# A change to a kernel

A Trainium2 kernel in raw Bass. Each change is traced through the code before it is run; then its result is given, and at the end why.

## The inputs

From the reference program:

~~~python
kernel_name = 'mk_macaron_d2_jaxref_r8_6e0142'
~~~

The reference program's inputs, by name, type and shape:

~~~text
L0_attn_x: float32 [8, 256, 128]
L0_attn_ln_gamma: float32 [128]
L0_attn_ln_beta: float32 [128]
L0_attn_w_qkv: float32 [128, 3072]
L0_attn_w_out: float32 [1024, 128]
L0_attn_b_out: float32 [128]
L0_ffn_ew: float32 [6, 3]
L0_ffn_act_w: float32 [6]
L0_ffn_We: float32 [20, 128, 128]
L0_ffn_be: float32 [20, 128]
L0_ffn_Wq: float32 [6, 128, 128]
L0_ffn_Wk: float32 [6, 128, 128]
L0_ffn_Wv: float32 [6, 128, 128]
L0_ffn_Wo: float32 [6, 128, 128]
L0_ffn_ln_g: float32 [128]
L0_ffn_ln_b: float32 [128]
L1_attn_in_proj_w: float32 [512, 128]
L1_attn_conv1d_w: float32 [256, 1, 4]
L1_attn_conv1d_bias: float32 [256]
L1_attn_x_proj_w: float32 [96, 256]
L1_attn_dt_proj_w: float32 [256, 64]
L1_attn_dt_proj_b: float32 [256]
L1_attn_A_log: float32 [256, 16]
L1_attn_D: float32 [256]
L1_attn_conv1db_w: float32 [256, 1, 4]
L1_attn_conv1db_bias: float32 [256]
L1_attn_x_projb_w: float32 [96, 256]
L1_attn_dt_projb_w: float32 [256, 64]
L1_attn_dt_projb_b: float32 [256]
L1_attn_A_b_log: float32 [256, 16]
L1_attn_D_b: float32 [256]
L1_attn_out_proj_w: float32 [128, 256]
L1_attn_fft_conv_w: float32 [512, 512, 5]
L1_attn_fft_conv_b: float32 [512]
L1_ffn_gate_w: float32 [128, 8]
L1_ffn_w1: float32 [8, 128, 64]
L1_ffn_w2: float32 [8, 64, 128]
L1_ffn_w3: float32 [8, 128, 64]
~~~

## The kernel

This version passes the check below. Parts that the changes do not touch are left out, as marked.

~~~python
from contextlib import ExitStack
import numpy as np
import concourse.bass as bass
from concourse import mybir
F32 = mybir.dt.float32
ALU = mybir.AluOpType
ACT = mybir.ActivationFunctionType
AX = mybir.AxisListType
P = 128
D = 128
B, N = 8, 256
TOK = B * N
# ... lines 13 to 62 left out
def norm_phase(k, tag, times=1, affine=None):
    nc = k.nc
    with ExitStack() as ctx:
# ... lines 66 to 80 left out
        def _(dve):
            for r in range(times):
# ... lines 83 to 96 left out
                for t in range(TT):
                    nc.vector.tensor_scalar(y[:, t, :], src[:, t, :], mv[:, t, 0:1], rs[:, t:t + 1],
                                            ALU.subtract, ALU.mult).then_inc(y_done, 1)
# ... lines 100 to 134 left out
def ffn_prepare(k, w):
    nc, d = k.nc, k.d
    with ExitStack() as ctx:
# ... lines 138 to 182 left out
        def _(dve):
            dve.wait_ge(loaded, 16 * len(loads))
            nc.vector.tensor_scalar(ewq[:, :], ew[:, 0, :], float(DH) ** -0.5, None, ALU.mult).then_inc(scaled, 1)
            nc.vector.tensor_copy(w.identb[:, :], k.ident[:, :])
            dve.wait_ge(scaled, 1)
            for c in range(NODES):
                dve.wait_ge(products, c + 1)
                nc.vector.tensor_scalar(w.wq[:, c, :], ps[:, c, 0:D], ewq[:, c:c + 1], None, ALU.mult)
                nc.vector.tensor_scalar(w.wk[:, c, :], ps[:, c, D:2 * D], ew[:, 1, c:c + 1], None, ALU.mult)
                nc.vector.tensor_scalar(w.wv[:, c, :], ps[:, c, 2 * D:3 * D], ew[:, 2, c:c + 1], None, ALU.mult)
                nc.vector.tensor_scalar(w.we[:, c, :], we[:, c, :], ew[:, 0, c:c + 1], None, ALU.mult)
                nc.vector.tensor_scalar(w.wo[:, c, :], wo[:, c, :], aw[:, c:c + 1], None, ALU.mult)
            dve.wait_ge(biases, 1)
            pb = ps[:, 6, 0:4 * NODES].rearrange("p (c e) -> p c e", e=4)
            nc.vector.tensor_tensor(bv[:, :], pb[:, :, 2], ew[:, 2, :], ALU.mult).then_inc(bv_sb, 1)
            nc.vector.tensor_tensor(w.bq[:, :], pb[:, :, 0], ewq[:, :], ALU.mult)
            nc.vector.tensor_tensor(w.bk[:, :], pb[:, :, 1], ew[:, 1, :], ALU.mult)
            nc.vector.tensor_tensor(beq[:, :], be[:, 0, :], ew[:, 0, :], ALU.mult).then_inc(chain, 1)
            dve.wait_ge(bvo_ps, 1)
            nc.vector.tensor_tensor(bvo[:, :], ps[:, 7, 0:NODES], aw[:, :], ALU.mult).then_inc(chain, 1)
# ... lines 203 to 211 left out
        self.two = n % 2
def ffn_item(step, lag):
    return Item(step - lag) if 0 <= step - lag < ITEMS else None
def ffn_phase(k, w, tag):
    nc, d = k.nc, k.d
    with ExitStack() as ctx:
        nodes = [k.xT] + [k.sb(f"{tag}_node{c}", [P, TOK], ctx) for c in range(NODES)]
        qf = k.sb(f"{tag}_qf", [P, 2, 2, N], ctx)
        parts = k.sb(f"{tag}_parts", [P, 2, 6, N], ctx, BF16)
# ... lines 221 to 249 left out
        def _(sp):
            for step in steps:
                f = ffn_item(step, 1)
                if f:
# ... lines 254 to 258 left out
                    sp.dma_start(out.rearrange("t p n -> p t n"), parts[:, f.two, :, :]).then_inc(s["scr_in"], 16)
# ... lines 260 to 279 left out
        def _(pe):
# ... lines 281 to 302 left out
            def queries(f):
# ... lines 304 to 307 left out
                elif f.n:
# ... lines 309 to 314 left out
            def values(m, e, o):
                if o:
                    pe.wait_ge(s["cf_sb"], o.n + 1)
                elif e:
# ... lines 319 to 334 left out
            def context(u):
# ... lines 336 to 341 left out
                elif u.n:
# ... lines 343 to 472 left out
        def _(dve):
# ... lines 474 to 481 left out
            def normalize(o):
# ... lines 483 to 488 left out
                for half in range(2):
                    last = nc.vector.tensor_tensor(
                        cn[:, half, :, :, :], ct[:, :, half, :, 0:DH],
                        rsum[:, :, half, :].rearrange("p g (h o) -> p g h o", o=1).broadcast_to([P, NG, GROUP, DH]),
                        ALU.mult)
# ... lines 494 to 512 left out
        def _(pool):
            def negate(m):
# ... lines 515 to 517 left out
                nc.gpsimd.tensor_scalar(nmx[:, :, :], mx[:, m.two, :, :], -1.0, None, ALU.mult).then_inc(s["nmx_sb"], 1)
# ... lines 519 to 523 left out
                nc.gpsimd.tensor_tensor(mr[:, :, :], nmx[:, :, :], mp[:, :, 0, :], ALU.subtract).then_inc(s["mr_sb"], 1)
# ... lines 525 to 527 left out
                nc.gpsimd.tensor_tensor(mp[:, :, 2, :], mr[:, :, :], mp[:, :, 1, :], ALU.subtract).then_inc(s["mp_sb"], 1)
            def split(f):
# ... lines 530 to 532 left out
                nc.gpsimd.tensor_copy(parts[:, f.two, 0:6:5, :], qf[:, f.two, :, :]).then_inc(s["hi_sb"], 1)
# ... lines 534 to 536 left out
                nc.gpsimd.tensor_tensor(r1[:, :, :], qf[:, f.two, :, :], parts[:, f.two, 0:6:5, :], ALU.subtract)\
                    .then_inc(s["r1_sb"], 1)
                pool.wait_ge(s["r1_sb"], f.n + 1)
                nc.gpsimd.tensor_copy(parts[:, f.two, 1:5:3, :], r1[:, :, :]).then_inc(s["mid_sb"], 1)
                pool.wait_ge(s["mid_sb"], f.n + 1)
                nc.gpsimd.tensor_tensor(parts[:, f.two, 2:4, :], r1[:, :, :], parts[:, f.two, 1:5:3, :], ALU.subtract)\
# ... lines 543 to 554 left out
def ffn_end(k, tag, node, banks):
    nc = k.nc
    with ExitStack() as ctx:
# ... lines 558 to 591 left out
        def _(dve):
# ... lines 593 to 603 left out
            chained(nc.vector.tensor_scalar(gb[:, :, :], gb[:, :, :], 0.5, None, ALU.mult), 2 * TT + 1)
            chained(nc.vector.tensor_tensor(y[:, :, :], y[:, :, :], mv[:, :, 0:1].broadcast_to([P, TT, D]), ALU.subtract),
# ... lines 606 to 608 left out
            chained(nc.vector.tensor_tensor(y[:, :, :], y[:, :, :],
                                            rs[:, :].rearrange("p (t o) -> p t o", o=1).broadcast_to([P, TT, D]), ALU.mult),
                    2 * TT + 4)
            chained(nc.vector.tensor_tensor(y[:, :, :], y[:, :, :], gb[:, 0:1, :].broadcast_to([P, TT, D]), ALU.mult),
# ... lines 613 to 626 left out
        self.two = n % 2
def attn_unit(step, lag):
    return Unit(step - lag) if 0 <= step - lag < UNITS_A else None
def attn_phase(k):
    nc, d = k.nc, k.d
    with ExitStack() as ctx:
# ... lines 633 to 664 left out
        def _(pe):
# ... lines 666 to 672 left out
            def values(f, o):
                if o:
                    pe.wait_ge(s["x_sb"], o.n + 1)
                elif f.n:
# ... lines 677 to 702 left out
            def context(t):
# ... lines 704 to 708 left out
                elif o:
# ... lines 710 to 746 left out
        def _(dve):
            def rotate(f, which):
# ... lines 749 to 751 left out
                for i in range(2):
                    last = nc.vector.tensor_tensor(turned[:, which, i, :, :], proj[:, :, :],
                                                   rope[:, i:i + 1, :].broadcast_to([P, 2, N]), ALU.mult)
# ... lines 755 to 761 left out
            def negate(m, pair):
                dve.wait_ge(s["mx_sb"], 2 * m.n + pair + 1)
                nc.vector.tensor_scalar(nmx[:, m.two, 4 * pair:4 * pair + 4], mx[:, m.two, 4 * pair:4 * pair + 4], -scale,
                                        None, ALU.mult).then_inc(s["nmx_sb"], 1)
# ... lines 766 to 769 left out
            def normalize(m):
                dve.wait_ge(s["rinv_sb"], 2 * m.n + 1)
                for i in range(4):
                    last = nc.vector.tensor_scalar(pr[:, m.two, i, :], pr[:, m.two, i, :], rinv[:, m.two, i:i + 1],
                                                   None, ALU.mult)
# ... lines 775 to 807 left out
        def _(pool):
            def rotate(f, which):
# ... lines 810 to 812 left out
                nc.gpsimd.tensor_tensor(rot[:, f.two, which, 0, :], turned[:, which, 0, 0, :], turned[:, which, 1, 1, :],
                                        ALU.subtract).then_inc(s["rot_sb"], 1)
                nc.gpsimd.tensor_tensor(rot[:, f.two, which, 1, :], turned[:, which, 0, 1, :], turned[:, which, 1, 0, :],
                                        ALU.add).then_inc(s["rot_sb"], 1)
            def normalize(m):
                pool.wait_ge(s["rinv_sb"], 2 * m.n + 2)
                for i in range(4, 8):
                    last = nc.gpsimd.tensor_scalar(pr[:, m.two, i, :], pr[:, m.two, i, :], rinv[:, m.two, i:i + 1],
                                                   None, ALU.mult)
# ... lines 822 to 874 left out
def moe_phase(k, tag):
# ... lines 876 to 878 left out
    with ExitStack() as ctx:
# ... lines 880 to 957 left out
        def _(pool):
# ... lines 959 to 963 left out
            def multiply(t, p):
# ... lines 965 to 967 left out
                nc.gpsimd.tensor_tensor(h[:, p, :], u1[:, p, :], u3[:, p, :], ALU.mult).then_inc(s["h_sb"], 1)
# ... lines 969 to 991 left out
        def _(dve):
# ... lines 993 to 1002 left out
            chained(nc.vector.tensor_tensor(lg[:, :, :], lp, wide(mx[:, :], EXPERTS), ALU.subtract))
# ... lines 1004 to 1006 left out
            chained(nc.vector.tensor_tensor(lg[:, :, :], lg[:, :, :], wide(mx[:, :], EXPERTS), ALU.mult))
# ... lines 1008 to 1014 left out
            chained(nc.vector.tensor_tensor(gate[:, :, :], lg[:, :, :], rest[:, :, :], ALU.subtract))
            def finish(t, p):
# ... lines 1017 to 1019 left out
                nc.vector.scalar_tensor_tensor(xs, yv, 0.5, xs, ALU.mult, ALU.add).then_inc(s["x_sb"], 1)
            def scale(t, p):
# ... lines 1022 to 1026 left out
                for u, a in ((u1, a1), (u3, a3)):
                    last = nc.vector.tensor_tensor(u[:, p, :].rearrange("p (e j) -> p e j", j=HID),
                                                   a[p][:, :].rearrange("p (e j) -> p e j", j=HID), gt, ALU.mult)
                last.then_inc(s["u_sb"], 1)
            def two(pair):
                scale(pair * 2, 0)
                finish(pair * 2 - 2, 0)
                scale(pair * 2 + 1, 1)
                finish(pair * 2 - 1, 1)
            scale(0, 0)
            scale(1, 1)
            two(1)
            with dve.Fori(2, TT // 2) as pair:
                two(pair)
            finish(TT - 2, 0)
            finish(TT - 1, 1)
CH_I, STATE, DT_RANK, TAPS = 256, 16, 64, 4
DC = CH_I // P
FREQ_TAPS = 5
PAD = FREQ_TAPS // 2
EDGE = TAPS - 1
HBUFS = 3
BC_SLOTS = (4, 6)
SG = 4
SU = STATE // SG
XC_CH = 2 * DC
class Seq:
    def __init__(self, b):
        self.b, self.parity, self.third = b, b % 2, b % 3
def mamba_schedule(step):
    seqs = [None, None] + [Seq(b) for b in range(B)] + [None, None]
    for n in range(B + 2):
        step(seqs[n + 2], seqs[n + 1], seqs[n])
def mamba_phase(k):
    nc, d = k.nc, k.d
    with ExitStack() as ctx:
        win = k.sb("mb_win", [P, 2 * CH_I], ctx)
        wc = k.sb("mb_wc", [P, 2, TAPS, CH_I], ctx)
        cvb = k.sb("mb_cvb", [P, 2, DC], ctx)
        xpw = k.sb("mb_xpw", [P, 2, DC, 2, P], ctx)
        dtw = k.sb("mb_dtw", [P, 2, CH_I], ctx)
        dtb = k.sb("mb_dtb", [P, 2, DC], ctx)
        an = k.sb("mb_an", [P, 2, DC, STATE], ctx)
        dp = k.sb("mb_dp", [P, 2, DC], ctx)
        wop = k.sb("mb_wop", [P, DC, D], ctx)
        pick = k.sb("mb_pick", [P, 2 * STATE], ctx)
        sel = k.sb("mb_sel", [P, 2 * STATE, P], ctx, BF16)
        fa = k.sb("mb_fa", [P, 2, 2 * N], ctx)
        gm = k.sb("mb_gm", [P, DC, 3, CH_I], ctx)
        gi = k.sb("mb_gi", [P, XC_CH, 2 * N], ctx)
        cw = k.sb("mb_cw", [P, XC_CH, FREQ_TAPS, 2 * CH_I], ctx)
        cb = k.sb("mb_cb", [P, XC_CH], ctx)
        xb = k.sb("mb_xb", [P, 2, EDGE + N + EDGE], ctx)
        xc = k.sb("mb_xc", [P, 3, 2, DC, N], ctx)
        sz = k.sb("mb_sz", [P, 2, DC, N], ctx)
        bc = k.sb("mb_bc", [P, 2, 2, N], ctx, BF16)
        bcf = k.sb("mb_bcf", [P, N], ctx)
        bcr = k.sb("mb_bcr", [P, N], ctx)
        bct = k.sb("mb_bct", [P, N], ctx, BF16)
        dts = k.sb("mb_dts", [P, N], ctx)
        e = k.sb("mb_e", [P, 2, DC, N], ctx)
        dl = k.sb("mb_dl", [P, 2, 2, DC, N], ctx)
        dx = k.sb("mb_dx", [P, 2, 2, DC, N], ctx)
        da = k.sb("mb_da", [P, 2, DC, SG, N], ctx)
        h = k.sb("mb_h", [P, HBUFS, DC, SG, N], ctx)
        ys = k.sb("mb_ys", [P, 2, DC, N], ctx)
        yr = k.sb("mb_yr", [P, DC, N], ctx)
        xt = k.sb("mb_xt", [P, 2, CH_I], ctx)
        yk = k.sb("mb_yk", [P, DC, 2 * N], ctx)
        fc = k.sb("mb_fc", [P, XC_CH, N + 2 * PAD], ctx)
        fs = yk[:, :, :].rearrange("p c (a n) -> p (c a) n", a=2)
        uk = k.sb("mb_uk", [P, 2, 2 * CH_I], ctx)
        sq = uk
        vv = k.sb("mb_vv", [P, DC, N], ctx)
        nm = k.sb("mb_nm", [P, DC], ctx)
        zo = k.sb("mb_zo", [P, DC], ctx)
        zm = k.sb("mb_zm", [P, DC], ctx)
        st = k.sb("mb_st", [P, DC, 6], ctx)
        mv = k.sb("mb_mv", [P, DC, 2], ctx)
        sd = k.sb("mb_sd", [P, DC], ctx)
        rs = k.sb("mb_rs", [P, DC], ctx)
        b_bank = k.psum("mb_b", [P, SG, N], ctx)
        c_bank = k.psum("mb_c", [P, SG, N], ctx)
        y_bank = k.psum("mb_y", [P, DC, N], ctx)
# ... lines 1111 to 1117 stand in the diff
        s = {n: k.sem(f"mb_{n}", ctx) for n in names}
        block = ctx.enter_context(nc.Block())
        loads = [(win, "win"), (cvb, "cvb"), (xpw, "xpw"), (dtw, "dtw"), (dtb, "dtb"), (an, "alog"), (dp, "dp"),
                 (wop, "wop"), (pick, "pick"), (fa, "fa"), (gm, "gm"), (gi, "gi"), (cw, "cw"), (cb, "cb")]
        UNITS = 2 * SU
        OUT_SLOT = 6
        FREQ = 8
        LOADS = 16 * (len(loads) + 1)
        def since(eng, name, n):
            if n > 0:
                eng.wait_ge(s[name], n)
        @block.sync
        def _(sp):
            for t, n in loads:
                sp.dma_start(t[tuple([slice(None)] * len(t.shape))], d[n]).then_inc(s["loaded"], 16)
            sp.dma_start(wc[:, :, :, :], d["cvr"].partition_broadcast(P)).then_inc(s["loaded"], 16)
        @block.tensor
        def _(pe):
            def project(f, slot):
                if slot in (0, 1):
                    if slot == 0:
                        pe.wait_ge(s["xb_sb"], f.b + 1)
                        since(pe, "sz_sb", f.b)
                    else:
                        pe.wait_ge(s["xc_sb"], 2 * f.b + 1)
                    for c in range(DC):
                        for tap in range(TAPS):
                            at = tap if slot == 0 else 2 * EDGE - tap
                            last = nc.tensor.matmul(w_bank[:, c, :], wc[:, slot, tap, c * P:(c + 1) * P],
                                                    xb[:, f.parity, at:at + N], start=tap == 0, stop=tap == TAPS - 1)
                    last.then_inc(s["x_ps"], 1)
                elif slot == 7:
                    pe.wait_ge(s["u_sb"], 2 * f.b + 2)
                    since(pe, "x_sb", f.b - 1)
                    for c in range(DC):
                        last = nc.tensor.matmul(w_bank[:, c, :], win[:, CH_I + c * P:CH_I + (c + 1) * P],
                                                xb[:, f.parity, EDGE:EDGE + N], start=True, stop=True)
                    last.then_inc(s["z_ps"], 1)
                elif slot in (2, 4):
                    r = (slot - 2) // 2
                    if r == 0:
                        pe.wait_ge(s["xc_sb"], 2 * f.b + 2)
                    else:
                        pe.wait_ge(s["u_sb"], 2 * f.b + 1)
                    for part in range(2):
                        for c in range(DC):
                            last = nc.tensor.matmul(w_bank[:, part, :], xpw[:, r, c, part, :], xc[:, f.third, r, c, :],
                                                    start=c == 0, stop=c == DC - 1)
                    last.then_inc(s["bcdt_ps"], 1)
                elif slot in (3, 5):
                    r = (slot - 3) // 2
                    pe.wait_ge(s["dts_sb"], 2 * f.b + r + 1)
                    for c in range(DC):
                        last = nc.tensor.matmul(w_bank[:, c, :], dtw[:, r, c * P:(c + 1) * P], dts[:, :], start=True, stop=True)
                    last.then_inc(s["u_ps"], 1)
            def frequency(m, slot, half):
                seen = m.b * FREQ
                def turn(n, bank, fn):
                    since(pe, "f_sb", seen + max(n - 1, 0))
                    fn(f_bank[bank]).then_inc(s["f_ps"], 1)
                if slot == 0 and half == 0:
                    def positions(o):
                        for l in range(2):
                            last = nc.tensor.matmul(o[:, l * CH_I:(l + 1) * CH_I], xb[:, m.parity, EDGE + l * P:EDGE + (l + 1) * P],
                                                    win[:, 0:CH_I], start=True, stop=True)
                        return last
                    turn(0, 0, positions)
                elif slot == 0:
                    pe.wait_ge(s["f_sb"], seen + 1)
                    for c in range(DC):
                        def dft_l(o, c=c):
                            for l in range(2):
                                last = nc.tensor.matmul(o[:, :], xt[:, l, c * P:(c + 1) * P], fa[:, l, :], start=l == 0, stop=l == 1)
                            return last
                        turn(1 + c, (1 + c) % 2, dft_l)
                elif slot == 1 and half == 1:
                    pe.wait_ge(s["f_sb"], seen + 3)
                    for part in range(2):
                        def dft_d(o, part=part):
                            for mc in range(DC):
# ... lines 1198 to 1206 left out
                elif slot in (2, 3, 4, 5):
# ... lines 1208 to 1219 left out
                elif slot == 6:
# ... lines 1221 to 1228 left out
                elif slot == 7 and half == 1:
# ... lines 1230 to 1237 left out
            def spread(m, un, which):
                r, g = divmod(un, SU)
                bank, name, read = ((b_bank, "b_ps", "dbu_sb"), (c_bank, "c_ps", "hc_sb"))[which]
                if un == 0:
                    pe.wait_ge(s["bc_sb"], 2 * m.b + 2)
                since(pe, read, DC * (m.b * UNITS + un))
                for i in range(SG):
                    last = nc.tensor.matmul(bank[:, i, :], sel[:, which * STATE + g * SG + i, :], bc[:, m.parity, r, :],
                                            start=True, stop=True)
                last.then_inc(s[name], 1)
            def total(m, un):
                r, g = divmod(un, SU)
                n = m.b * UNITS + un
                pe.wait_ge(s["hs_sb"], DC * (n + 1))
                if g == 0 and r == 0:
                    since(pe, "yr_sb", m.b)
                elif g == 0:
# ... lines 1255 to 1259 left out
            def project_out(o, f, m):
# ... lines 1261 to 1263 left out
                elif m:
                    pe.wait_ge(s["sz_sb"], m.b + 1)
                else:
                    pe.wait_ge(s["x_sb"], o.b)
                for half in range(2):
                    for c in range(DC):
                        last = nc.tensor.matmul(w_bank[:, 0, half * P:(half + 1) * P], ys[:, o.parity, c, half * P:(half + 1) * P],
# ... lines 1271 to 1305 left out
        def _(act):
            def front(f, slot):
                if slot in (0, 1):
                    act.wait_ge(s["x_ps"], 2 * f.b + slot + 1)
                    since(act, "yr_sb", f.b - 2)
# ... lines 1311 to 1313 left out
                    last.then_inc(s["xc_sb"], 1)
                elif slot in (2, 4):
                    r = (slot - 2) // 2
                    act.wait_ge(s["bcdt_ps"], 2 * f.b + r + 1)
                    nc.scalar.activation(bc[:, f.parity, r, :], w_bank[:, 0, :], ACT.Copy).then_inc(s["bc1_sb"], 1)
                    since(act, "bcr_sb", 2 * f.b + r)
                    nc.scalar.activation(bcf[:, :], w_bank[:, 0, :], ACT.Copy).then_inc(s["bcf_sb"], 1)
                    nc.scalar.activation(dts[:, :], w_bank[:, 1, :], ACT.Copy).then_inc(s["dts_sb"], 1)
                elif slot in (3, 5):
                    r = (slot - 3) // 2
                    act.wait_ge(s["u_ps"], 2 * f.b + r + 1)
                    for c in range(DC):
                        last = nc.scalar.activation(dl[:, f.parity, r, c, :], w_bank[:, c, :], ACT.Identity, bias=dtb[:, r, c:c + 1])
                    last.then_inc(s["u_sb"], 1)
                elif slot == 7:
                    act.wait_ge(s["z_ps"], f.b + 1)
                    since(act, "yt_sb", f.b - 1)
                    nc.scalar.activation(sz[:, f.parity, :, :], w_bank[:, :, :], ACT.Silu).then_inc(s["sz_sb"], 1)
            def softplus(f):
                act.wait_ge(s["u_sb"], 2 * f.b + 2)
                since(act, "dl_sb", f.b)
                nc.scalar.activation(e[:, :, :, :], dl[:, f.parity, :, :, :], ACT.Abs).then_inc(s["abs_sb"], 1)
# ... lines 1336 to 1339 left out
            def decay(m, un, chunks=range(DC)):
                r, g = divmod(un, SU)
                if un == 0:
                    act.wait_ge(s["dl_sb"], m.b + 1)
                since(act, "scan_sb", DC * (m.b * UNITS + un - 1))
                for c in chunks:
                    for i in range(SG):
                        n = g * SG + i
                        last = nc.scalar.activation(da[:, un % 2, c, i, 1:N], dl[:, m.parity, r, c, 1:N], ACT.Exp,
                                                    scale=an[:, r, c, n:n + 1])
                if c == DC - 1:
                    last.then_inc(s["da_sb"], 1)
            def frequency(m, slot):
                seen = m.b * FREQ
                if slot == 0:
                    for c in range(DC):
                        act.wait_ge(s["f_ps"], seen + 2 + c)
                        nc.scalar.activation(yk[:, c, :], f_bank[(1 + c) % 2][:, :], ACT.Copy).then_inc(s["f_sb"], 1)
                elif slot == 1:
                    for part in range(2):
                        act.wait_ge(s["f_ps"], seen + 4 + part)
                        nc.scalar.activation(fc[:, part * DC:(part + 1) * DC, PAD:PAD + N],
                                             f_bank[(1 + part) % 2][:, :].rearrange("p (c n) -> p c n", c=DC), ACT.Copy)\
                            .then_inc(s["f_sb"], 1)
                elif slot == 5:
                    act.wait_ge(s["f_ps"], seen + 6)
                    for oc in range(XC_CH):
                        last = nc.scalar.activation(fs[:, oc, :], f_bank[(1 + oc // 2) % 2][:, (oc % 2) * N:(oc % 2 + 1) * N],
                                                    ACT.Silu, bias=cb[:, oc:oc + 1])
                    last.then_inc(s["f_sb"], 1)
                elif slot == 6:
                    act.wait_ge(s["f_ps"], seen + 7)
                    for kc in range(2):
                        last = nc.scalar.activation(uk[:, kc, :], f_bank[(1 + kc) % 2][:, :], ACT.Copy)
                    last.then_inc(s["f_sb"], 1)
                elif slot == 7:
                    act.wait_ge(s["f_ps"], seen + 8)
                    for dc in range(DC):
                        last = nc.scalar.activation(sq[:, dc, :], f_bank[(1 + dc) % 2][:, :], ACT.Square)
                    last.then_inc(s["f_sb"], 1)
            def transposed(m):
                act.wait_ge(s["f_ps"], m.b * FREQ + 1)
                nc.scalar.activation(xt[:, :, :].rearrange("p l c -> p (l c)"), f_bank[0][:, :], ACT.Copy)\
                    .then_inc(s["f_sb"], 1)
            def step(f, m, o):
                if m:
                    transposed(m)
                    decay(m, 0, range(1, DC))
                if o:
                    act.wait_ge(s["sq2_sb"], o.b + 1)
                    nc.scalar.activation(vv[:, :, :], vv[:, :, :], ACT.Sqrt).then_inc(s["v_sb"], 1)
                for slot in range(UNITS):
                    if f and 2 <= slot <= 6:
                        front(f, slot - 1)
                    if f and slot == 0:
                        front(f, 0)
                    if m and slot == 0:
                        frequency(m, 0)
                    if m and slot < UNITS - 1:
                        decay(m, slot + 1)
                    if m and 0 < slot < UNITS - 1:
                        frequency(m, slot)
                    if o and slot == 0:
                        act.wait_ge(s["zo_sb"], o.b + 1)
                        act.wait_ge(s["v_sb"], o.b + 1)
                        for c in range(DC):
                            last = nc.scalar.activation(vv[:, c, :], vv[:, c, :], ACT.Copy, scale=zo[:, c:c + 1])
                        last.then_inc(s["vz_sb"], 1)
                    if o and slot == 2:
                        act.wait_ge(s["mv_sb"], DC * (o.b + 1))
                        nc.scalar.activation(sd[:, :], mv[:, :, 1], ACT.Sqrt, bias=k.eps[:, :]).then_inc(s["sd_sb"], 1)
                    if o and slot == 3:
                        act.wait_ge(s["nm_sb"], o.b + 1)
                        for c in range(DC):
                            last = nc.scalar.activation(vv[:, c, :], vv[:, c, :], ACT.Identity, scale=rs[:, c:c + 1],
                                                        bias=nm[:, c:c + 1])
                        last.then_inc(s["vn_sb"], 1)
                    if f and slot == 6:
                        softplus(f)
                    if f and slot == 7:
                        front(f, 7)
                    if m and slot == 7:
                        frequency(m, 7)
                    if f and slot == 7:
                        decay(f, 0, range(1))
            act.wait_ge(s["loaded"], LOADS)
            nc.scalar.activation(an[:, :, :, :], an[:, :, :, :], ACT.Exp).then_inc(s["an_exp"], 1)
            act.wait_ge(s["consts"], 1)
            act.wait_ge(s["zeroed"], 3)
            mamba_schedule(step)
# ... lines 1430 to 1451 stand in the diff
                                                   e[:, :, :, :].rearrange("p r c n -> p (r c n)"), ALU.max, ALU.add)\
                        .then_inc(s["dl_sb"], 1)
                    dve.wait_ge(s["dl_sb"], f.b + 1)
                    nc.vector.scalar_tensor_tensor(dx[:, f.parity, :, :, :].rearrange("p r c n -> p (r c n)"),
                                                   dl[:, f.parity, :, :, :].rearrange("p r c n -> p (r c n)"), 1.0,
                                                   xc[:, f.third, :, :, :].rearrange("p r c n -> p (r c n)"), ALU.mult, ALU.mult)\
                        .then_inc(s["dx_sb"], 1)
            def scan(m, un):
                r, g = divmod(un, SU)
                n = m.b * UNITS + un + 1
                hb = h[:, (n - 1) % HBUFS, :, :, :]
                if un == 0:
                    dve.wait_ge(s["dx_sb"], m.b + 1)
                dve.wait_ge(s["b_ps"], n)
                since(dve, "y_ps", n - HBUFS)
                for c in range(DC):
                    nc.vector.tensor_tensor(hb[:, c, :, :], b_bank[:, :, :],
                                            dx[:, m.parity, r, c:c + 1, :].broadcast_to([P, SG, N]), ALU.mult)\
                        .then_inc(s["dbu_sb"], 1)
                dve.wait_ge(s["da_sb"], n)
                for c in range(DC):
                    flat = hb[:, c, :, :].rearrange("p i n -> p (i n)")
                    dve.wait_ge(s["dbu_sb"], DC * (n - 1) + c + 1)
                    nc.vector.tensor_tensor_scan(flat, da[:, un % 2, c, :, :].rearrange("p i n -> p (i n)"), flat, 0.0,
                                                 ALU.mult, ALU.add).then_inc(s["scan_sb"], 1)
                dve.wait_ge(s["c_ps"], n)
                for c in range(DC):
                    dve.wait_ge(s["scan_sb"], DC * (n - 1) + c + 1)
                    nc.vector.tensor_tensor(hb[:, c, :, :], hb[:, c, :, :], c_bank[:, :, :], ALU.mult).then_inc(s["hc_sb"], 1)
            def collect(m, r):
                dve.wait_ge(s["y_ps"], m.b * UNITS + (r + 1) * SU)
                if r == 0:
                    since(dve, "o_ps", m.b - 1)
                dst = (ys[:, m.parity, :, :], yr)[r]
                for c in range(DC):
                    last = nc.vector.scalar_tensor_tensor(dst[:, c, :], xc[:, m.third, r, c, :], dp[:, r, c:c + 1],
                                                          y_bank[:, c, :], ALU.mult, ALU.add)
                last.then_inc(s[("yf_sb", "yr_sb")[r]], 1)
            def energy(o):
                dve.wait_ge(s["f_sb"], FREQ * (o.b + 1))
                nc.vector.scalar_tensor_tensor(vv[:, :, :], sq[:, :, 0:N], 1.0, sq[:, :, N:2 * N], ALU.mult, ALU.add).then_inc(s["sq2_sb"], 1)
            def strengths(o):
                n = o.b + 1
                nc.vector.tensor_reduce(zm[:, :], sz[:, o.parity, :, :], AX.X, ALU.max).then_inc(s["zmax"], 1)
                dve.wait_ge(s["zmax"], n)
                since(dve, "vz_sb", n - 1)
                nc.vector.scalar_tensor_tensor(zo[:, :], zm[:, :], -1.0, zm[:, :], ALU.mult, ALU.max).then_inc(s["zo_sb"], 1)
            def spreads(o):
                n = o.b + 1
                dve.wait_ge(s["vz_sb"], n)
                for c in range(DC):
                    nc.vector.bn_stats(st[:, c, :], vv[:, c, :]).then_inc(s["st_sb"], 1)
            def gather(o):
                n = o.b + 1
                yf = ys[:, o.parity, :, :]
                collect(o, 1)
                dve.wait_ge(s["yr_sb"], n)
                nc.vector.scalar_tensor_tensor(yf[:, :, :], yf[:, :, :], 1.0, yr[:, :, ::-1], ALU.mult, ALU.add)\
                    .then_inc(s["ysum_sb"], 1)
                dve.wait_ge(s["ysum_sb"], n)
                nc.vector.scalar_tensor_tensor(yf[:, :, :], yf[:, :, :], 1.0, sz[:, o.parity, :, :], ALU.mult, ALU.mult)\
                    .then_inc(s["ym_sb"], 1)
            def moments(o):
                n = o.b + 1
                yf = ys[:, o.parity, :, :]
                dve.wait_ge(s["st_sb"], DC * n)
                for c in range(DC):
                    nc.vector.bn_aggr(mv[:, c, :], st[:, c, :]).then_inc(s["mv_sb"], 1)
            def combine(o):
                n = o.b + 1
                yf = ys[:, o.parity, :, :]
                dve.wait_ge(s["sd_sb"], n)
                nc.vector.reciprocal(rs[:, :], sd[:, :]).then_inc(s["rs_sb"], 1)
                dve.wait_ge(s["rs_sb"], n)
                dve.wait_ge(s["mv_sb"], DC * n)
                nc.vector.scalar_tensor_tensor(nm[:, :], mv[:, :, 0], -1.0, rs[:, :], ALU.mult, ALU.mult).then_inc(s["nm_sb"], 1)
            def join(o):
                n = o.b + 1
                yf = ys[:, o.parity, :, :]
                dve.wait_ge(s["vn_sb"], n)
                dve.wait_ge(s["ym_sb"], n)
                nc.vector.scalar_tensor_tensor(yf[:, :, :], yf[:, :, :], 1.0, vv[:, :, :], ALU.mult, ALU.add)\
                    .then_inc(s["yt_sb"], 1)
            def add_output(o):
                dve.wait_ge(s["o_ps"], o.b + 1)
                xs = k.x[:, 2 * o.b:2 * o.b + 2, :]
                nc.vector.tensor_tensor(xs, xs, w_bank[:, 0, :].rearrange("p (t e) -> p t e", t=2), ALU.add)\
                    .then_inc(s["x_sb"], 1)
            def step(f, m, o):
                if o:
                    energy(o)
                for slot in range(UNITS):
                    if m and slot == SU + 2:
                        collect(m, 0)
                    if m:
                        scan(m, slot)
                    if o:
                        if slot == 0:
                            strengths(o)
                        elif slot == 1:
                            spreads(o)
                            gather(o)
                            moments(o)
                        elif slot == 2:
                            combine(o)
                        elif slot == 3:
                            join(o)
                        elif slot == OUT_SLOT:
                            add_output(o)
                    if f:
                        front(f, slot)
            nc.vector.memset(da[:, :, :, :, 0:1], 0.0).then_inc(s["zeroed"], 1)
            nc.vector.memset(xb[:, :, :], 0.0).then_inc(s["zeroed"], 1)
            nc.vector.memset(fc[:, :, :], 0.0).then_inc(s["zeroed"], 1)
            dve.wait_ge(s["an_exp"], 1)
            nc.vector.tensor_scalar(an[:, :, :, :], an[:, :, :, :], -1.0, None, ALU.mult).then_inc(s["consts"], 1)
            nc.vector.tensor_copy(sel[:, :, :], pick[:, :].rearrange("p (e o) -> p e o", o=1).broadcast_to([P, 2 * STATE, P]))\
                .then_inc(s["sel_sb"], 1)
            dve.wait_ge(s["loaded"], LOADS)
            nc.vector.tensor_tensor(wc[:, :, :, :].rearrange("p r t c -> p (r t) c"),
                                    wc[:, :, :, :].rearrange("p r t c -> p (r t) c"),
                                    win[:, 0:CH_I].rearrange("p (o c) -> p o c", o=1).broadcast_to([P, 2 * TAPS, CH_I]), ALU.mult)\
                .then_inc(s["wc_sb"], 1)
            mamba_schedule(step)
        @block.gpsimd
        def _(pool):
            def halve(m, un):
                n = m.b * UNITS + un + 1
                hb = h[:, (n - 1) % HBUFS, :, :, :]
                for c in range(DC):
                    pool.wait_ge(s["hc_sb"], DC * (n - 1) + c + 1)
                    nc.gpsimd.tensor_tensor(hb[:, c, 0:2, :], hb[:, c, 0:2, :], hb[:, c, 2:4, :], ALU.add).then_inc(s["half_sb"], 1)
                for c in range(DC):
                    pool.wait_ge(s["half_sb"], DC * (n - 1) + c + 1)
                    nc.gpsimd.tensor_tensor(hb[:, c, 0, :], hb[:, c, 0, :], hb[:, c, 1, :], ALU.add).then_inc(s["hs_sb"], 1)
            def fetch(b):
# ... lines 1588 to 1595 stand in the diff
                        fetch(f.b + 1)
            pool.wait_ge(s["zeroed"], 3)
            fetch(0)
            mamba_schedule(step)
def store_phase(k):
    nc = k.nc
    with ExitStack() as ctx:
        stored = k.sem("stored", ctx)
        block = ctx.enter_context(nc.Block())
        @block.sync
        def _(sp):
            sp.dma_start(k.d["out"], k.x[:, :, :]).then_inc(stored, 16)
            sp.wait_ge(stored, 16)
PHASES = ("ffn1", "attn", "ffn2", "moe1", "mamba", "moe2")
def program(nc, d, phases=PHASES):
    with ExitStack() as ctx:
        k = Kernel(nc, d, ctx)
        gb = k.sb("at_gb", [P, 2])
        load_phase(k, gb)
        weights = ExitStack()
        w = None
        for n, phase in enumerate(phases):
            if phase.startswith("ffn") and w is None:
                w = FfnWeights(k, weights)
                ffn_prepare(k, w)
            if w and not any(p.startswith("ffn") for p in phases[n:]):
                weights.close()
                w = None
            norm_phase(k, f"n{n}", *((2, (gb[:, 0:1], gb[:, 1:2])) if phase == "attn" else ()))
            if phase.startswith("ffn"):
                ffn_phase(k, w, f"f{n}")
            elif phase == "attn":
                attn_phase(k)
            elif phase.startswith("moe"):
                moe_phase(k, f"m{n}")
            else:
                mamba_phase(k)
        store_phase(k)
        weights.close()
def layout(i):
    f = np.float32
    a = {n: np.asarray(v) for n, v in i.items()}
    x = a["L0_attn_x"].reshape(TT, P, D).transpose(1, 0, 2)
    edges = np.array([node_sources(c)[1] for c in range(NODES)])
    we = a["L0_ffn_We"][edges]
    def by_dim(w):
        return w.reshape(NODES, D, HEADS, DH).transpose(1, 0, 3, 2).reshape(D, NODES, D)
    slot = np.arange(P)[:, None]
    wqkv = a["L0_attn_w_qkv"].reshape(D, 3, QUADS, 4, 2, HALF)
    angle = np.arange(N)[:, None] / 10000.0 ** (np.arange(0, DA, 2) / DA)[None, :]
    rope = np.stack([np.tile(np.cos(angle).T, (4, 1)), np.tile(np.sin(angle).T, (4, 1))], 1).astype(f)
    cos2 = np.cos(2 * np.pi * (np.outer(np.arange(N), np.arange(N)) % N) / N)
    sin2 = np.sin(2 * np.pi * (np.outer(np.arange(N), np.arange(N)) % N) / N)
    rows = lambda m: m.reshape(-1, P, m.shape[1]).transpose(1, 0, 2)
    inverse = np.concatenate([np.concatenate([cos2, sin2], 1), np.concatenate([-sin2, cos2], 1)]) / N
    m = {n: a["L1_attn_" + n] for n in ("conv1d_w", "conv1db_w", "conv1d_bias", "conv1db_bias", "x_proj_w", "x_projb_w", "dt_proj_w",
                                        "dt_projb_w", "dt_proj_b", "dt_projb_b", "A_log", "A_b_log", "D", "D_b", "fft_conv_w")}
    def both(forward, backward):
        v = np.stack([m[forward], m[backward]])
        return v.reshape(2, DC, P, *v.shape[2:]).transpose(2, 0, 1, *range(3, v.ndim + 1))
    xpw = np.zeros((P, 2, DC, 2, P), f)
    for r, n in enumerate(("x_proj_w", "x_projb_w")):
        wt = m[n].T.reshape(DC, P, DT_RANK + 2 * STATE).transpose(1, 0, 2)
        for i in range(3):
            xpw[:, r, :, 0, i * 2 * STATE:(i + 1) * 2 * STATE] = wt[:, :, DT_RANK:]
        xpw[:, r, :, 1, :DT_RANK] = wt[:, :, :DT_RANK]
    dtw = np.zeros((P, 2, CH_I), f)
    dtw[:DT_RANK] = np.stack([m["dt_proj_w"].T, m["dt_projb_w"].T], 1)
    w13 = {n: a[f"L1_ffn_{n}"].transpose(1, 0, 2).reshape(D, EXPERTS * HID) for n in ("w1", "w3")}
    return {
        "x": x,
        "ident": np.eye(P, dtype=f),
        "weT": we.transpose(3, 1, 0, 2),
        "weq": we[:, 0].transpose(1, 0, 2),
        "wq": by_dim(a["L0_ffn_Wq"]),
        "wk": by_dim(a["L0_ffn_Wk"]),
        "wv": a["L0_ffn_Wv"].transpose(1, 0, 2),
        "wo": a["L0_ffn_Wo"].transpose(1, 0, 2),
        "be": a["L0_ffn_be"][edges].transpose(2, 1, 0),
        "ew": np.broadcast_to(a["L0_ffn_ew"].T, (P, 3, NODES)),
# ... lines 1676 to 1716 left out
~~~

## The check

Each version is built for the chip and then run in the instruction-level simulator with its race detector on. The run must end, and the outputs must be finite and agree with the reference within bounds. A version can fail by a data race, a semaphore race, a deadlock, NaN or inf, wrong values, a read of memory that it has not written, or a refusal by the build. The simulator fills memory that was never written with NaN and refuses most reads of bytes that still belong to an earlier tile.

## Change 1, to the kernel above

~~~diff
--- before.py
+++ after.py
@@ -1111,7 +1111,7 @@
         f_bank = [k.psum(f"mb_f{i}", [P, 512], ctx) for i in range(2)]
         w_bank = k.psum("mb_w", [P, 2, N], ctx)
         names = ["loaded", "zeroed", "consts", "wc_sb", "an_exp", "sel_sb", "xb_sb",
-                 "x_ps", "z_ps", "sz_sb", "xc_sb", "bcdt_ps", "bc1_sb", "bcf_sb", "dts_sb", "bcr_sb", "bc2_sb",
+                 "x_ps", "z_ps", "sz_sb", "xc_sb", "bcdt_ps", "bc1_sb", "bcf_sb", "dts_sb", "bcr_sb", "bc2_sb", "bc3_sb",
                  "bc_sb", "u_ps", "u_sb", "abs_sb", "exp_sb", "ln_sb", "dl_sb", "dx_sb", "zmax", "zo_sb",
                  "b_ps", "c_ps", "da_sb", "dbu_sb", "scan_sb", "hc_sb", "half_sb", "hs_sb", "y_ps", "yf_sb", "yr_sb", "ysum_sb", "ym_sb",
                  "f_ps", "f_sb", "sq2_sb", "v_sb", "vz_sb", "st_sb", "mv_sb", "sd_sb", "rs_sb", "nm_sb", "vn_sb", "yt_sb", "o_ps", "x_sb"]
@@ -1430,22 +1430,7 @@
         @block.vector
         def _(dve):
             def front(f, slot):
-                if slot in BC_SLOTS:
-                    r = BC_SLOTS.index(slot)
-                    n = 2 * f.b + r + 1
-                    dve.wait_ge(s["bc1_sb"], n)
-                    dve.wait_ge(s["bcf_sb"], n)
-                    since(dve, "bc_sb", n - 1)
-                    nc.vector.scalar_tensor_tensor(bcr[:, :], bcf[:, :], 1.0, bc[:, f.parity, r, :], ALU.mult, ALU.subtract)\
-                        .then_inc(s["bcr_sb"], 1)
-                    dve.wait_ge(s["bcr_sb"], n)
-                    nc.vector.tensor_copy(bct[64:96, :], bcr[64:96, :]).then_inc(s["bc2_sb"], 1)
-                    nc.vector.tensor_copy(bc[32:64, f.parity, r, :], bcr[32:64, :])
-                    dve.wait_ge(s["bc2_sb"], n)
-                    nc.vector.scalar_tensor_tensor(bc[64:96, f.parity, r, :], bcr[64:96, :], 1.0, bct[64:96, :],
-                                                   ALU.mult, ALU.subtract)\
-                        .then_inc(s["bc_sb"], 1)
-                elif slot == 7:
+                if slot == 7:
                     dve.wait_ge(s["ln_sb"], f.b + 1)
                     nc.vector.scalar_tensor_tensor(dl[:, f.parity, :, :, :].rearrange("p r c n -> p (r c n)"),
                                                    dl[:, f.parity, :, :, :].rearrange("p r c n -> p (r c n)"), 0.0,
@@ -1588,8 +1573,24 @@
                 since(pool, "z_ps", b - 1)
                 since(pool, "f_ps", (b - 2) * FREQ + 1)
                 nc.gpsimd.tensor_copy(xb[:, b % 2, EDGE:EDGE + N], k.xT[:, b * N:(b + 1) * N]).then_inc(s["xb_sb"], 1)
+            def parts(f, r):
+                n = 2 * f.b + r + 1
+                pool.wait_ge(s["bc1_sb"], n)
+                pool.wait_ge(s["bcf_sb"], n)
+                since(pool, "bc_sb", n - 1)
+                nc.gpsimd.tensor_tensor(bcr[:, :], bcf[:, :], bc[:, f.parity, r, :], ALU.subtract).then_inc(s["bcr_sb"], 1)
+                pool.wait_ge(s["bcr_sb"], n)
+                nc.gpsimd.tensor_copy(bct[64:96, :], bcr[64:96, :]).then_inc(s["bc2_sb"], 1)
+                pool.wait_ge(s["bc2_sb"], n)
+                nc.gpsimd.tensor_copy(bc[32:64, f.parity, r, :], bcr[32:64, :]).then_inc(s["bc3_sb"], 1)
+                pool.wait_ge(s["bc3_sb"], n)
+                nc.gpsimd.tensor_tensor(bc[64:96, f.parity, r, :], bcr[64:96, :], bct[64:96, :], ALU.subtract)\
+                    .then_inc(s["bc_sb"], 1)
+                pool.wait_ge(s["bc_sb"], n)
             def step(f, m, o):
                 for un in range(UNITS):
+                    if f and un in BC_SLOTS:
+                        parts(f, BC_SLOTS.index(un))
                     if m:
                         halve(m, un)
                     if f and un == SU and f.b + 1 < B:
~~~

### Trace

1. Hunks in order.
   - Hunk 1 adds the semaphore name "bc3_sb".
   - Hunk 2 removes the `slot in BC_SLOTS` branch from the Vector `front`. That takes away waits on bc1_sb, bcf_sb, bc_sb, bcr_sb and bc2_sb, and the writes of `bcr`, `bct` and `bc` rows 32:96.
   - Hunk 3 adds `parts(f, r)` on GpSimd with the same buffers and bc3_sb.
   - Hunk 3 also calls it in the Pool `step` before `halve(m, un)` at un = 4 and 6.

2. The new name. `s = {n: k.sem(...) for n in names}` creates bc3_sb. Its only increment is the copy into `bc[32:64, ...]`, and its only wait is `pool.wait_ge(s["bc3_sb"], n)`. The phase now names 55 semaphores against the 256 on the core, of which some are reserved. Nothing printed points to exhaustion.

3. Counts. n = 2*f.b + r + 1.
   - For f.b = 0 the calls give n = 1 and 2; for f.b = 3, 7 and 8; for f.b = 7, 15 and 16.
   - Each call increments bcr_sb, bc2_sb, bc3_sb and bc_sb once, so every wait for n is met exactly by the instruction before it.
   - The only incrementer of each of the four is now Pool, because the Vector branch is gone. Two engines do not feed one count.

4. Do consecutive Pool instructions read each other's output unordered? The Trainium skill on the GPSIMD engine says that consecutive Pool instructions are no barrier between the Q7 cores.
   - The subtraction into `bcr` is followed by a wait on bcr_sb.
   - `bct` is followed by a wait on bc2_sb.
   - The copy into `bc[32:64]` is followed by a wait on bc3_sb.
   - The last subtraction is followed by a wait on bc_sb.
   - All four are closed by completion waits, and the next `halve` starts after bc_sb = n.

5. Inputs of the first subtraction. ACT `front` slot 2 or 4 writes `bc[:, f.parity, r, :]` (bc1_sb) and `bcf` (bcf_sb). Pool waits for n on both.
   - For n = 1 both increments come from r = 0 of sequence 0.
   - Could ACT overwrite `bcf` while Pool reads it? ACT has `since(act, "bcr_sb", 2 * f.b + r)` in front of the `bcf` write. For r = 1 of b = 0 that is bcr_sb ≥ 1, the completed Pool subtraction. That closes it.

6. Overwriting `bc`. Its slot is parity and r. For f.b = 2 ACT and then Pool rewrite the slot of sequence 0.
   - Its readers are the `spread` matmuls of sequence 0, two steps earlier.
   - ACT waits bcdt_ps from PE matmuls that follow those in PE order, and MATMULs complete in program order. Pool follows ACT through bc1_sb.
   - Reader side: `spread` at un == 0 waits bc_sb ≥ 2*m.b + 2, which is the last write of r = 1. The row 32:64 copy is complete by then because the final subtraction issues only after the bc3_sb wait.

7. Values. The removed branch computed (bcf*1) - bc, copied rows 64:96 to the bf16 `bct`, put rows 32:64 into `bc`, and stored bcr - bct in rows 64:96.
   - The new code does the same with plain subtraction. Row ranges and dtypes are unchanged.
   - Row 32:64 of `bc` is read whole by the first subtraction before it is replaced; the bcr_sb wait orders that.
   - The order of the `bct` copy and the row 32:64 copy is immaterial.

8. Legality. All operands are SBUF: `bcf` and `bcr` F32, `bc` and `bct` BF16. No PSUM is touched, which GpSimd could not reach. Mixed F32/BF16 subtraction on GpSimd already occurs in the FFN `split`, both to F32 (`r1`) and to BF16 (`parts[:, f.two, 2:4, :]`). Within each copy or final subtraction, operands start at the same partition, 32 or 64. Fp32 arithmetic followed by a bf16 write is the same work. No name `parts` is shadowed inside `mamba_phase`.

9. Does moving the work in front of `halve` close a cycle? Take a middle step with f = 3, m = 2.
   - Pool at un = 4 waits bc1_sb 7, from ACT slot 3 `front(f, 2)`. Before it ACT has passed `decay(m, 3)`, which needs scan_sb through unit 1.
   - Scans of units 0 to 3 need y_ps of at most unit 0 of this sequence. Pool has already halved units 0 to 3.
   - `front(f, 2)` needs PE `project(f, 2)`, which waits xc_sb from ACT slot 2.
   - So nothing on the printed path needs `halve(m, 4)`.

10. The second call, un = 6. It needs ACT slot 5 `front(f, 4)`, after `decay(m, 5)` (scan_sb through unit 3), and PE `project(f, 4)`, which waits u_sb from ACT slot 4 `front(f, 3)`.
    - Halves 0 to 5 are issued already, so `total` through unit 5 can proceed.
    - Scan 7 on Vector needs y_ps of unit 4, also available.
    - ACT `frequency(m, 5)` stands after `front(f, 4)`.
    - The PE step order is left out. A cycle would require PE to put `total(m, 4)` before `project(f, 2)` or `total(m, 6)` before `project(f, 4)`, and the printed lines do not show it.

11. First and last trips. With f.b = 0 and m = None, Pool runs `fetch(0)`, then parts(0, 0), then `fetch(1)` at un = 4. That fetch serves the next step and no wait of parts(0, 0) depends on it. With f = None no call is made, and halving runs as before. At f.b = 7 the fetch is skipped.

12. What Vector lost. Did another Vector access rely on the removed waits?
    - Slot 7 `dl` update has its own ln_sb wait, which follows ACT's `front` writes of `xc` and `dl`, so the `dx` read of `xc` is covered.
    - `scan` has its b_ps, c_ps and da_sb waits.
    - `add_output` waits o_ps, and PE guards `w_bank` with x_sb.
    - `strengths` reads `sz` after `energy` waited f_sb, a later ACT increment than the `sz` write.
    - None used bc1_sb or bcf_sb.

13. Weighing. Every moved access has its producer wait and its reuse wait, and counts match. The riskiest new access is the Pool read of `bcf` and `bc` just after ACT, closed by `pool.wait_ge(s["bcf_sb"], n)` and `pool.wait_ge(s["bc1_sb"], n)`. The residual risk is a cycle through the unseen PE order. The forecast is that the version passes.

Verdict before the run: it passes the check (chance of passing: 88 in 100).

### Result

The version passed the check. It also gave the right result on a Trainium2 chip.

## Why change 1 passed

A near version failed with a data race:

~~~text
RaceCondition: Serialization hazard (Pool instruction with Q7 core 0 reading SBUF partitions 32-47 then Pool instruction with Q7 core 2 reading SBUF partitions 32-47): the earlier instruction is Pool instruction #1165 and engine Pool is only synchronized with Pool instructions through #1164 when the current instruction issues; two Q7 cores both reading, or both writing, the same 16 SBUF partitions at the same time can corrupt data and hang the Pool engine (seen on trn2 hardware). Make the Pool engine wait for the earlier instruction's completion before it issues the current one.
Earlier instruction:
[cut]
~~~

From that version to this one:

~~~diff
--- before.py
+++ after.py
@@ -1112,5 +1112,5 @@
         w_bank = k.psum("mb_w", [P, 2, N], ctx)
         names = ["loaded", "zeroed", "consts", "wc_sb", "an_exp", "sel_sb", "xb_sb",
-                 "x_ps", "z_ps", "sz_sb", "xc_sb", "bcdt_ps", "bc1_sb", "bcf_sb", "dts_sb", "bcr_sb", "bc2_sb",
+                 "x_ps", "z_ps", "sz_sb", "xc_sb", "bcdt_ps", "bc1_sb", "bcf_sb", "dts_sb", "bcr_sb", "bc2_sb", "bc3_sb",
                  "bc_sb", "u_ps", "u_sb", "abs_sb", "exp_sb", "ln_sb", "dl_sb", "dx_sb", "zmax", "zo_sb",
                  "b_ps", "c_ps", "da_sb", "dbu_sb", "scan_sb", "hc_sb", "half_sb", "hs_sb", "y_ps", "yf_sb", "yr_sb", "ysum_sb", "ym_sb",
@@ -1582,8 +1582,10 @@
                 pool.wait_ge(s["bcr_sb"], n)
                 nc.gpsimd.tensor_copy(bct[64:96, :], bcr[64:96, :]).then_inc(s["bc2_sb"], 1)
-                nc.gpsimd.tensor_copy(bc[32:64, f.parity, r, :], bcr[32:64, :])
                 pool.wait_ge(s["bc2_sb"], n)
+                nc.gpsimd.tensor_copy(bc[32:64, f.parity, r, :], bcr[32:64, :]).then_inc(s["bc3_sb"], 1)
+                pool.wait_ge(s["bc3_sb"], n)
                 nc.gpsimd.tensor_tensor(bc[64:96, f.parity, r, :], bcr[64:96, :], bct[64:96, :], ALU.subtract)\
                     .then_inc(s["bc_sb"], 1)
+                pool.wait_ge(s["bc_sb"], n)
             def step(f, m, o):
                 for un in range(UNITS):
~~~

The easiest place to break was the core map when operand starts change, which data dependence does not reveal. The rule comes from the message: two Q7 cores that both read, or both write, the same 16 partitions at the same time can corrupt data and hang the Pool engine. Cores count from the operand's start partition, so `bcr[32:64, :]` gives partitions 32-47 to core 0, while an operand starting at 0 gives them to core 2.

In the near version the copy into `bc[32:64, f.parity, r, :]` had no increment. The wait on bc2_sb covered only the copy before it, which matches "only synchronized with Pool instructions through #1164", so #1165 is likely the `bc[32:64]` copy. The later instruction starts at 0. It is likely `fetch(1)`'s copy into `xb` on the first trip, where m is None and `fetch` adds no wait; in later steps it could be `halve`.

Here the copy increments bc3_sb and `pool.wait_ge(s["bc3_sb"], n)` holds Pool until it has finished. The last `pool.wait_ge(s["bc_sb"], n)` does the same for the subtraction on 64:96, whose core 0 reads the partitions that core 4 of a start-0 instruction reads. Inside the call, the bcr_sb wait separates the start-0 subtraction from the shifted copies.

The trace in hindsight. The forecast was right. Step 4 decided it, since it lists the four completion waits and notes that `halve` starts only after bc_sb = n. Its reason was one instruction reading another's output; two cores reading the same partitions with no data dependence was not considered.

Step 6 is false in "two steps earlier": sequence 0 is m when f is sequence 1, so most of its `spread` matmuls run one step before f.b = 2.

Steps 6, 9 and 10 lean on the PE step order, which is left out. The pass settles the doubt about a cycle through it for the checked run, and the legality of the Pool operands.

To carry over. When work moves to GpSimd with operands that start at different partitions, recount which Q7 core serves each 16 partitions from each start, and check for a completion wait between Pool instructions that share partitions under different cores, even where both only read.
